# A change to a kernel

A Trainium2 kernel in Tile for eight cores. Each change is traced through the code before it is run; then its result is given, and at the end why.

## The inputs

From the reference program:

~~~python
kernel_name = 'mk_prb_d1_jaxref_r4_49d362'
~~~

The reference program's inputs, by name, type and shape, before any split over the cores:

~~~text
L0_attn_x: bfloat16 [4, 512, 512]
L0_attn_Win: bfloat16 [2048, 512]
L0_attn_Wconv: bfloat16 [1024, 1, 4]
L0_attn_bconv: bfloat16 [1024]
L0_attn_Wx: bfloat16 [160, 1024]
L0_attn_Wdt: bfloat16 [1024, 128]
L0_attn_bdt: bfloat16 [1024]
L0_attn_Wout: bfloat16 [512, 1024]
L0_attn_A_log: bfloat16 [1024, 16]
L0_attn_D: bfloat16 [1024]
L0_ffn_w_gating: bfloat16 [2, 512, 2048]
L0_ffn_w_linear: bfloat16 [2048, 512]
~~~

## The kernel

This version passes the check below.

~~~python
import concourse.bass as bass
import concourse.tile as tile
from concourse import mybir
from concourse.libnrt import PhysicalAddress, get_dma_mask_from_physical, logical_to_physical_core_id
from concourse.masks import make_identity
BF = mybir.dt.bfloat16
F16 = mybir.dt.float16
F32 = mybir.dt.float32
I16 = mybir.dt.int16
AF = mybir.ActivationFunctionType
ALU = mybir.AluOpType
POOL = mybir.EngineType.Pool
GROUPS = [list(range(8))]
L = 512
H = 512
NT = 4
ND = 4
N = 16
R = 128
NK = 8
EPS = 1e-5
S8 = 2.0 ** -8
RC = 1.5 * 2.0 ** 30
def input_shard_spec():
    b = ("core_a", "core_b")
    return {
        "L0_attn_x": (b, None, None),
        "L0_attn_Wconv": ("hbm", None, None),
        "L0_attn_bconv": ("hbm",),
        "L0_attn_Wx": (None, "hbm"),
        "L0_attn_Wdt": ("hbm", None),
        "L0_attn_bdt": ("hbm",),
        "L0_attn_Wout": (None, "hbm"),
        "L0_attn_A_log": ("hbm", None),
        "L0_attn_D": ("hbm",),
        "L0_ffn_w_gating": (None, None, "hbm"),
        "L0_ffn_w_linear": ("hbm", None),
    }
def _pair_send(tc, cc, dst, src_of_rank, sem):
    for arm in tc.SwitchCoreId([POOL]):
        lg = arm.logical
        me = lg % 8
        peer = lg - me + (me ^ 1)
        pp = logical_to_physical_core_id(peer, arm.node_id_4, trn_type="TRN2")
        pa = PhysicalAddress.from_phys(pp)
        mask = get_dma_mask_from_physical(arm.pa.phys, pp)
        cc.remote_dma(dst, src_of_rank(me), remote_sem=sem, pid=pa.pnc,
                      routing_id=arm.pa.rid, dma_engine_mask=mask)
def kernel(tc: tile.TileContext, ins: dict, outs: list) -> None:
    nc = tc.nc
    x_d, Win_d = ins["L0_attn_x"], ins["L0_attn_Win"]
    out_d = outs[0]
    half = nc.sync.partition_id() % 2
    vhalf = nc.vector.partition_id() % 2
    with (
        tc.sbuf_pool(name="sb", bufs=1) as sb,
        tc.sbuf_pool(name="wk", bufs=2) as wk,
        tc.psum_pool(name="ps", bufs=2) as ps,
    ):
        x = sb.tile([128, NT, H], BF, name="x")
        nc.sync.dma_start(out=x[:], in_=x_d[0].rearrange("(t p) h -> p t h", p=128))
        win = sb.tile([128, 8, H], BF, name="win", tag="s1")
        nc.sync.dma_start(out=win[:, 0:4, :], in_=Win_d[bass.ds(half * 512, 512), :].rearrange("(t p) h -> p t h", p=128))
        wcv = sb.tile([128, ND, 4], BF, name="wcv")
        nc.gpsimd.dma_start(out=wcv[:], in_=ins["L0_attn_Wconv"][:, :, :].rearrange("(t p) o k -> p t (o k)", p=128))
        smal = sb.tile([128, 3, ND], BF, name="smal")
        for i, k in enumerate(("L0_attn_bconv", "L0_attn_bdt", "L0_attn_D")):
            nc.gpsimd.dma_start(out=smal[:, i, :], in_=ins[k][:].rearrange("(t p) -> p t", p=128))
        alog = sb.tile([128, ND, N], BF, name="alog")
        nc.gpsimd.dma_start(out=alog[:], in_=ins["L0_attn_A_log"][:, :].rearrange("(t p) n -> p t n", p=128))
        wx = sb.tile([128, H], BF, name="wx")
        wx2 = sb.tile([32, H], BF, name="wx2")
        nc.scalar.dma_start(out=wx[:], in_=ins["L0_attn_Wx"][0:128, :])
        nc.scalar.dma_start(out=wx2[:], in_=ins["L0_attn_Wx"][128:160, :])
        nc.sync.dma_start(out=win[:, 4:8, :], in_=Win_d[bass.ds(half * 512 + 1024, 512), :].rearrange("(t p) h -> p t h", p=128))
        wdt = sb.tile([128, ND, R], BF, name="wdt")
        nc.scalar.dma_start(out=wdt[:], in_=ins["L0_attn_Wdt"][:, :].rearrange("(t p) r -> p t r", p=128))
        wg = sb.tile([128, 2, 4, 1024], BF, name="wg", tag="big")
        for g in range(2):
            nc.sync.dma_start(out=wg[:, g], in_=ins["L0_ffn_w_gating"][g].rearrange("(k p) f -> p k f", p=128))
        wl = sb.tile([128, NK, H], BF, name="wl")
        nc.sync.dma_start(out=wl[:], in_=ins["L0_ffn_w_linear"][:, :].rearrange("(k p) f -> p k f", p=128))
        wo = sb.tile([128, 4, H], BF, name="wo")
        nc.sync.dma_start(out=wo[:], in_=ins["L0_attn_Wout"][:, :].rearrange("(k p) f -> p k f", p=128))
        idb = sb.tile([128, 128], BF, name="idb")
        make_identity(nc, idb[:])
        idh = sb.tile([128, 128], F16, name="idh")
        nc.vector.tensor_copy(idh[:], idb[:])
        sm = sb.tile([128, 3, ND], F32, name="sm")
        nc.vector.tensor_copy(sm[:], smal[:])
        st = sb.tile([128, NT, 6], F32, name="st")
        mv = sb.tile([128, NT, 2], F32, name="mv")
        rs = sb.tile([128, NT], F32, name="rs")
        rs8 = sb.tile([128, NT], F32, name="rs8")
        for t in range(NT):
            nc.vector.bn_stats(st[:, t, :], x[:, t, :])
            nc.vector.bn_aggr(mv[:, t, :], st[:, t, :])
        nc.vector.tensor_scalar(rs[:], mv[:, :, 1], EPS, None, ALU.add)
        nc.scalar.activation(rs[:], rs[:], AF.Sqrt)
        nc.vector.reciprocal(rs[:], rs[:])
        nc.vector.tensor_scalar(rs8[:], rs[:], S8, None, ALU.mult)
        xn = sb.tile([128, NT, H], BF, name="xn", tag="s3")
        xq = sb.tile([128, NT, H], F16, name="xq", tag="s4")
        for t in range(NT):
            nc.vector.tensor_scalar(xn[:, t, :], x[:, t, :], mv[:, t, 0:1], rs[:, t:t + 1], ALU.subtract, ALU.mult)
        for t in range(NT):
            nc.vector.tensor_scalar(xq[:, t, :], x[:, t, :], mv[:, t, 0:1], rs8[:, t:t + 1], ALU.subtract, ALU.mult)
        def qround(ap):
            v = ap.bitcast(I16)
            nc.vector.tensor_scalar(v, v, RC, RC, ALU.add, ALU.subtract)
        qround(xq[:])
        def transp(dst, srcs, ident, dt, eng):
            p = ps.tile([128, 512], dt, name="tp", tag="tp")
            w = 0
            for s in srcs:
                rows = s.shape[0]
                nc.tensor.transpose(p[:, w:w + rows], s, ident[:rows, :rows])
                w += rows
            if eng == "v":
                nc.vector.tensor_copy(dst, p[:, :w])
            else:
                nc.scalar.copy(dst, p[:, :w])
        winT = sb.tile([128, 4, 1024], BF, name="winT", tag="s2")
        xnT = sb.tile([128, 4, L], BF, name="xnT")
        for k in range(4):
            transp(winT[:, k, 0:512], [win[:, e, k * 128:(k + 1) * 128] for e in range(4)], idb, BF, "s")
        for k in range(4):
            transp(xnT[:, k, :], [xn[:, t, k * 128:(k + 1) * 128] for t in range(NT)], idb, BF, "v")
        dgc = sb.tile([128, ND, 4, 128], BF, name="dgc")
        wcf = sb.tile([128, ND, 4], F32, name="wcf")
        nc.gpsimd.tensor_copy(wcf[:], wcv[:])
        for d in range(ND):
            for k in range(4):
                nc.vector.tensor_scalar(dgc[:, d, k, :], idb[:], wcf[:, d, k:k + 1], None, ALU.mult)
        dgD = sb.tile([128, ND, 128], BF, name="dgD")
        for d in range(ND):
            nc.vector.tensor_scalar(dgD[:, d, :], idb[:], sm[:, 2, d:d + 1], None, ALU.mult)
        hsp = sb.tile([128, ND, L + 4], BF, name="hsp")
        nc.gpsimd.memset(hsp[:, :, 0:4], 0.0)
        u = sb.tile([128, ND, L], BF, name="u")
        for d in range(ND):
            p = ps.tile([128, L], F32, name="mm", tag="mm", bufs=4)
            for k in range(4):
                nc.tensor.matmul(p[:], winT[:, k, d * 128:(d + 1) * 128], xnT[:, k, :], start=(k == 0), stop=(k == 3))
            nc.scalar.copy(hsp[:, d, 4:], p[:])
        for d in range(ND):
            p = ps.tile([128, L], F32, name="mm", tag="mm", bufs=4)
            for k in range(4):
                nc.tensor.matmul(p[:], dgc[:, d, k, :], hsp[:, d, 1 + k:1 + k + L], start=(k == 0), stop=(k == 3))
            nc.scalar.activation(u[:, d, :], p[:], AF.Silu, bias=sm[:, 0, d:d + 1])
        wxT = sb.tile([128, ND, 160], BF, name="wxT")
        for d in range(ND):
            transp(wxT[:, d, :], [wx[:, d * 128:(d + 1) * 128], wx2[:, d * 128:(d + 1) * 128]], idb, BF, "v")
        wdtT = sb.tile([128, 512], BF, name="wdtT")
        transp(wdtT[:], [wdt[:, d, :] for d in range(ND)], idb, BF, "v")
        xp = sb.tile([128, 2, L], BF, name="xp")
        xr = sb.tile([128, 2, L], BF, name="xr")
        nc.gpsimd.memset(xp[:, 1, :], 0.0)
        p = ps.tile([128, L], F32, name="mm", tag="mm", bufs=4)
        for d in range(ND):
            nc.tensor.matmul(p[:], wxT[:, d, 0:128], u[:, d, :], start=(d == 0), stop=(d == 3))
        nc.vector.tensor_copy(xp[:, 0, :], p[:])
        p = ps.tile([128, L], F32, name="mm", tag="mm", bufs=4)
        for d in range(ND):
            nc.tensor.matmul(p[:32, :], wxT[:, d, 128:160], u[:, d, :], start=(d == 0), stop=(d == 3))
        nc.vector.tensor_copy(xp[0:32, 1, :], p[:32, :])
        with tc.collective(replica_groups=GROUPS, shared_outs=[xr[:]], sems=1, alternate_barrier_sems=True) as cc:
            _pair_send(tc, cc, xr[:], lambda r: xp[:], cc.sems[0])
            cc.wait_inc(cc.sems[0], 16, acquire=[xr[:]])
        for k in range(4):
            transp(winT[:, k, 512:1024], [win[:, 4 + e, k * 128:(k + 1) * 128] for e in range(4)], idb, BF, "v")
        sg = sb.tile([128, ND, L], BF, name="sg")
        for d in range(ND):
            p = ps.tile([128, L], F32, name="mm", tag="mm", bufs=4)
            for k in range(4):
                nc.tensor.matmul(p[:], winT[:, k, 512 + d * 128:512 + (d + 1) * 128], xnT[:, k, :], start=(k == 0), stop=(k == 3))
            nc.scalar.activation(sg[:, d, :], p[:], AF.Silu)
        xqT = sb.tile([128, 4, L], F16, name="xqT")
        for k in range(4):
            transp(xqT[:, k, :], [xq[:, t, k * 128:(k + 1) * 128] for t in range(NT)], idh, F16, "v")
        wgq = wg[:].bitcast(F16)
        for g in range(2):
            nc.vector.tensor_scalar(wgq[:, g], wg[:, g], S8, None, ALU.mult)
            qround(wg[:, g])
        wlq = wl[:].bitcast(F16)
        nc.vector.tensor_scalar(wlq, wl[:], S8, None, ALU.mult)
        qround(wl[:])
        act = sb.tile([128, NK, L], F16, name="act")
        for j in range(NK):
            pg = ps.tile([128, L], F32, name="mm", tag="mm", bufs=4)
            for k in range(4):
                nc.tensor.matmul(pg[:], wgq[:, 0, k, j * 128:(j + 1) * 128], xqT[:, k, :], start=(k == 0), stop=(k == 3))
            pu = ps.tile([128, L], F32, name="mm", tag="mm", bufs=4)
            for k in range(4):
                nc.tensor.matmul(pu[:], wgq[:, 1, k, j * 128:(j + 1) * 128], xqT[:, k, :], start=(k == 0), stop=(k == 3))
            g = wk.tile([128, L], BF, name="g")
            nc.scalar.activation(g[:], pg[:], AF.Gelu_apprx_tanh, scale=65536.0)
            nc.vector.scalar_tensor_tensor(act[:, j, :], pu[:], 256.0, g[:], ALU.mult, ALU.mult)
            qround(act[:, j, :])
        dtin = sb.tile([128, L], BF, name="dtin")
        nc.vector.tensor_add(dtin[:], xp[:, 0, :], xr[:, 0, :])
        bc = sb.tile([32, L], BF, name="bc")
        nc.vector.tensor_add(bc[:], xp[0:32, 1, :], xr[0:32, 1, :])
        bcb = sb.tile([128, 32, L], BF, name="bcb")
        for n0 in (0, 16, 8, 24):
            flat = wk.tile([1, 8, L], BF, name="flat", tag="dA")
            nc.sync.dma_start(out=flat[:], in_=bc[n0:n0 + 8, :])
            nc.gpsimd.partition_broadcast(bcb[:, n0:n0 + 8, :], flat[:])
        dt = sb.tile([128, ND, L], F32, name="dt", tag="s1")
        du = sb.tile([128, ND, L], BF, name="du", tag="s3")
        for d in range(ND):
            p = ps.tile([128, L], F32, name="mm", tag="mm", bufs=4)
            nc.tensor.matmul(p[:], wdtT[:, d * 128:(d + 1) * 128], dtin[:], start=True, stop=True)
            nc.scalar.activation(dt[:, d, :], p[:], AF.Softplus, bias=sm[:, 1, d:d + 1])
            nc.vector.tensor_mul(du[:, d, :], dt[:, d, :], u[:, d, :])
        aneg = sb.tile([128, ND, N], F32, name="aneg")
        nc.scalar.activation(aneg[:], alog[:], AF.Exp)
        nc.vector.tensor_scalar(aneg[:], aneg[:], -1.0, None, ALU.mult)
        woT = sb.tile([128, ND, H], BF, name="woT")
        for d in range(ND):
            transp(woT[:, d, :], [wo[:, k, d * 128:(d + 1) * 128] for k in range(4)], idb, BF, "v")
        ffo = sb.tile([128, NT, H], F32, name="ffo", tag="s2")
        for t in range(NT):
            p = ps.tile([128, L], F32, name="mm", tag="mm", bufs=4)
            for j in range(NK):
                nc.tensor.matmul(p[:], act[:, j, t * 128:(t + 1) * 128], wlq[:, j, :], start=(j == 0), stop=(j == NK - 1))
            nc.vector.tensor_scalar(ffo[:, t, :], p[:], 65536.0, None, ALU.mult)
            nc.vector.scalar_tensor_tensor(ffo[:, t, :], x[:, t, :], 0.5, ffo[:, t, :], ALU.mult, ALU.add)
        yg = sb.tile([128, ND, L], BF, name="yg", tag="s4")
        G = 4
        for d in range(ND):
            py = ps.tile([128, L], F32, name="y", tag="y")
            nc.tensor.matmul(py[:], dgD[:, d, :], u[:, d, :], start=True, stop=False)
            for n0 in range(0, N, G):
                dA = wk.tile([128, G, L], F32, name="dA")
                for j in range(G):
                    nc.scalar.activation(dA[:, j, :], dt[:, d, :], AF.Exp, scale=aneg[:, d, n0 + j:n0 + j + 1])
                nc.gpsimd.memset(dA[:, :, 0:1], 0.0)
                db = wk.tile([128, G, L], BF, name="db")
                nc.vector.tensor_mul(db[:], bcb[:, n0:n0 + G, :], du[:, d, :].unsqueeze(1).to_broadcast([128, G, L]))
                hh = wk.tile([128, G, L], BF, name="hh")
                nc.vector.tensor_tensor_scan(hh[:].rearrange("p g l -> p (g l)"), dA[:].rearrange("p g l -> p (g l)"),
                                             db[:].rearrange("p g l -> p (g l)"), 0.0, ALU.mult, ALU.add)
                hc = wk.tile([128, G, L], BF, name="hc")
                nc.vector.tensor_mul(hc[:], hh[:], bcb[:, 16 + n0:16 + n0 + G, :])
                for j in range(G):
                    nc.tensor.matmul(py[:], idb[:], hc[:, j, :], start=False, stop=(n0 + j == N - 1))
            nc.vector.tensor_mul(yg[:, d, :], py[:], sg[:, d, :])
        part = sb.tile([128, NT, H], BF, name="part")
        for t in range(NT):
            p = ps.tile([128, L], F32, name="mm", tag="mm", bufs=4)
            for d in range(ND):
                nc.tensor.matmul(p[:], yg[:, d, t * 128:(t + 1) * 128], woT[:, d, :], start=(d == 0), stop=(d == ND - 1))
            nc.vector.tensor_add(part[:, t, :], p[:], ffo[:, t, :])
        prt = sb.tile([128, 2, H], BF, name="prt")
        with tc.collective(replica_groups=GROUPS, shared_outs=[prt[:]], sems=1, alternate_barrier_sems=True) as cc:
            _pair_send(tc, cc, prt[:], lambda r: part[:, 2 * (1 - r % 2):2 * (1 - r % 2) + 2, :], cc.sems[0])
            cc.wait_inc(cc.sems[0], 16, acquire=[prt[:]])
        fin = sb.tile([128, 2, H], BF, name="fin")
        nc.vector.tensor_add(fin[:], prt[:], part[:, bass.ds(vhalf * 2, 2), :])
        every = sb.tile([128, 8, 2 * H], BF, name="every", tag="big")
        with tc.collective(replica_groups=GROUPS, shared_outs=[every[:]], sems=1, alternate_barrier_sems=True) as cc:
            cc.remote_dma_broadcast_einops(every[:], fin[:].rearrange("p t h -> p (t h)"), remote_sem=cc.sems[0], repeat="R p f -> S p R f")
            cc.wait_inc(cc.sems[0], 16, acquire=[every[:]])
        for r in range(8):
            eng = nc.sync if r % 2 == 0 else nc.scalar
            eng.dma_start(
                out=out_d[r // 2, (r % 2) * 256:(r % 2) * 256 + 256, :].rearrange("(t p) h -> p t h", p=128),
                in_=every[:, r, :].rearrange("p (t h) -> p t h", t=2))
~~~

## The check

Each version is built for the chip and then run in the instruction-level simulator with its race detector on. The run must end, and the outputs must be finite and agree with the reference within bounds. A version can fail by a data race, a semaphore race, a deadlock, NaN or inf, wrong values, a read of memory that it has not written, or a refusal by the build. The simulator fills memory that was never written with NaN and refuses most reads of bytes that still belong to an earlier tile. Tile gives a tile its slot at its first write; tiles of one tag take their slots in the order in which the code first writes them, while other ready work may be reordered; a deadlock over slots is found when the kernel is built.

## Change 1, to the kernel above

~~~diff
--- before.py
+++ after.py
@@ -10,6 +10,7 @@
 AF = mybir.ActivationFunctionType
 ALU = mybir.AluOpType
 POOL = mybir.EngineType.Pool
+ORDERED = {mybir.EngineType.PE, mybir.EngineType.Activation, mybir.EngineType.DVE}
 GROUPS = [list(range(8))]
 L = 512
 H = 512
@@ -21,6 +22,7 @@
 EPS = 1e-5
 S8 = 2.0 ** -8
 RC = 1.5 * 2.0 ** 30
+XC = 512 + 64 + 512
 def input_shard_spec():
     b = ("core_a", "core_b")
     return {
@@ -36,16 +38,13 @@
         "L0_ffn_w_gating": (None, None, "hbm"),
         "L0_ffn_w_linear": ("hbm", None),
     }
-def _pair_send(tc, cc, dst, src_of_rank, sem):
-    for arm in tc.SwitchCoreId([POOL]):
-        lg = arm.logical
-        me = lg % 8
-        peer = lg - me + (me ^ 1)
-        pp = logical_to_physical_core_id(peer, arm.node_id_4, trn_type="TRN2")
-        pa = PhysicalAddress.from_phys(pp)
-        mask = get_dma_mask_from_physical(arm.pa.phys, pp)
-        cc.remote_dma(dst, src_of_rank(me), remote_sem=sem, pid=pa.pnc,
-                      routing_id=arm.pa.rid, dma_engine_mask=mask)
+def _send(arm, cc, dst, src, peer_rank, sem):
+    lg = arm.logical
+    pp = logical_to_physical_core_id(lg - lg % 8 + peer_rank, arm.node_id_4, trn_type="TRN2")
+    pa = PhysicalAddress.from_phys(pp)
+    mask = get_dma_mask_from_physical(arm.pa.phys, pp)
+    cc.remote_dma(dst, src, remote_sem=sem, pid=pa.pnc, routing_id=arm.pa.rid, dma_engine_mask=mask)
+    return bin(mask).count("1")
 def kernel(tc: tile.TileContext, ins: dict, outs: list) -> None:
     nc = tc.nc
     x_d, Win_d = ins["L0_attn_x"], ins["L0_attn_Win"]
@@ -55,26 +54,31 @@
     with (
         tc.sbuf_pool(name="sb", bufs=1) as sb,
         tc.sbuf_pool(name="wk", bufs=2) as wk,
+        tc.tile_pool(name="dr", bufs=1, space=bass.MemoryType.DRAM) as dr,
         tc.psum_pool(name="ps", bufs=2) as ps,
+        tc.manual_schedule(engines=ORDERED),
     ):
+        V, S, P, T = nc.vector, nc.scalar, nc.gpsimd, nc.tensor
         x = sb.tile([128, NT, H], BF, name="x")
-        nc.sync.dma_start(out=x[:], in_=x_d[0].rearrange("(t p) h -> p t h", p=128))
+        for h in range(2):
+            nc.sync.dma_start(out=x[:, 2 * h:2 * h + 2], in_=x_d[0, 256 * h:256 * h + 256].rearrange("(t p) h -> p t h", p=128))
         win = sb.tile([128, 8, H], BF, name="win", tag="s1")
         nc.sync.dma_start(out=win[:, 0:4, :], in_=Win_d[bass.ds(half * 512, 512), :].rearrange("(t p) h -> p t h", p=128))
         wcv = sb.tile([128, ND, 4], BF, name="wcv")
-        nc.gpsimd.dma_start(out=wcv[:], in_=ins["L0_attn_Wconv"][:, :, :].rearrange("(t p) o k -> p t (o k)", p=128))
+        S.dma_start(out=wcv[:], in_=ins["L0_attn_Wconv"][:, :, :].rearrange("(t p) o k -> p t (o k)", p=128))
         smal = sb.tile([128, 3, ND], BF, name="smal")
-        for i, k in enumerate(("L0_attn_bconv", "L0_attn_bdt", "L0_attn_D")):
-            nc.gpsimd.dma_start(out=smal[:, i, :], in_=ins[k][:].rearrange("(t p) -> p t", p=128))
-        alog = sb.tile([128, ND, N], BF, name="alog")
-        nc.gpsimd.dma_start(out=alog[:], in_=ins["L0_attn_A_log"][:, :].rearrange("(t p) n -> p t n", p=128))
+        S.dma_start(out=smal[:, 0, :], in_=ins["L0_attn_bconv"][:].rearrange("(t p) -> p t", p=128))
         wx = sb.tile([128, H], BF, name="wx")
         wx2 = sb.tile([32, H], BF, name="wx2")
-        nc.scalar.dma_start(out=wx[:], in_=ins["L0_attn_Wx"][0:128, :])
-        nc.scalar.dma_start(out=wx2[:], in_=ins["L0_attn_Wx"][128:160, :])
+        S.dma_start(out=wx[:], in_=ins["L0_attn_Wx"][0:128, :])
+        S.dma_start(out=wx2[:], in_=ins["L0_attn_Wx"][128:160, :])
         nc.sync.dma_start(out=win[:, 4:8, :], in_=Win_d[bass.ds(half * 512 + 1024, 512), :].rearrange("(t p) h -> p t h", p=128))
         wdt = sb.tile([128, ND, R], BF, name="wdt")
-        nc.scalar.dma_start(out=wdt[:], in_=ins["L0_attn_Wdt"][:, :].rearrange("(t p) r -> p t r", p=128))
+        nc.sync.dma_start(out=wdt[:], in_=ins["L0_attn_Wdt"][:, :].rearrange("(t p) r -> p t r", p=128))
+        alog = sb.tile([128, ND, N], BF, name="alog")
+        nc.sync.dma_start(out=alog[:], in_=ins["L0_attn_A_log"][:, :].rearrange("(t p) n -> p t n", p=128))
+        for i, k in ((1, "L0_attn_bdt"), (2, "L0_attn_D")):
+            nc.sync.dma_start(out=smal[:, i, :], in_=ins[k][:].rearrange("(t p) -> p t", p=128))
         wg = sb.tile([128, 2, 4, 1024], BF, name="wg", tag="big")
         for g in range(2):
             nc.sync.dma_start(out=wg[:, g], in_=ins["L0_ffn_w_gating"][g].rearrange("(k p) f -> p k f", p=128))
@@ -85,185 +89,325 @@
         idb = sb.tile([128, 128], BF, name="idb")
         make_identity(nc, idb[:])
         idh = sb.tile([128, 128], F16, name="idh")
-        nc.vector.tensor_copy(idh[:], idb[:])
+        P.tensor_copy(idh[:], idb[:])
+        idx = sb.tile([128, 128], BF, name="idx")
+        P.tensor_scalar(idx[:], idb[:], 2.0 ** -17, None, ALU.mult)
+        hsp = sb.tile([128, ND, L + 4], BF, name="hsp", tag="s5")
+        P.memset(hsp[:, :, 0:4], 0.0)
+        xp = sb.tile([128, XC], BF, name="xp")
+        xr = sb.tile([128, XC], BF, name="xr")
+        P.memset(xp[:, 576:XC], 0.0)
+        wcf = sb.tile([128, ND, 4], F32, name="wcf")
         sm = sb.tile([128, 3, ND], F32, name="sm")
-        nc.vector.tensor_copy(sm[:], smal[:])
+        dgc = sb.tile([128, ND, 4, 128], BF, name="dgc")
+        dgD = sb.tile([128, ND, 128], BF, name="dgD")
+        P.tensor_copy(wcf[:], wcv[:])
+        for d in range(ND):
+            for k in range(4):
+                P.tensor_scalar(dgc[:, d, k, :], idb[:], wcf[:, d, k:k + 1], None, ALU.mult)
+        P.tensor_copy(sm[:], smal[:])
+        for d in range(ND):
+            P.tensor_scalar(dgD[:, d, :], idb[:], sm[:, 2, d:d + 1], None, ALU.mult)
+        NDA = 6
+        dAs = [sb.tile([128, 2, L], F32, name=f"dA{i}") for i in range(NDA)]
+        for t_ in dAs:
+            P.memset(t_[:, :, 0:1], 0.0)
+        warm = sb.tile([128, 1], F32, name="warm")
+        P.memset(warm[:], 1.0)
+        S.activation(warm[:], warm[:], AF.Sqrt)
+        def pst(tag, dt=F32, cols=L):
+            return ps.tile([128, cols], dt, name=tag, tag=tag)
+        def transp(dst, srcs, ident, dt, eng, tag):
+            p = pst(tag, dt)
+            w = 0
+            for s in srcs:
+                rows = s.shape[0]
+                T.transpose(p[:, w:w + rows], s, ident[:rows, :rows])
+                w += rows
+            src = p[:, :w]
+            if len(dst.shape) == 3:
+                src = src.rearrange("p (k t) -> p k t", k=dst.shape[1])
+            if eng == "v":
+                V.tensor_copy(dst, src)
+            else:
+                S.copy(dst, src)
+        def qround(ap):
+            v = ap.bitcast(I16)
+            V.tensor_scalar(v, v, RC, RC, ALU.add, ALU.subtract)
+        winT = sb.tile([128, 4, 1024], BF, name="winT")
+        xnT = sb.tile([128, 4, L], BF, name="xnT")
+        xqT = sb.tile([128, 4, L], F16, name="xqT")
         st = sb.tile([128, NT, 6], F32, name="st")
         mv = sb.tile([128, NT, 2], F32, name="mv")
         rs = sb.tile([128, NT], F32, name="rs")
         rs8 = sb.tile([128, NT], F32, name="rs8")
-        for t in range(NT):
-            nc.vector.bn_stats(st[:, t, :], x[:, t, :])
-            nc.vector.bn_aggr(mv[:, t, :], st[:, t, :])
-        nc.vector.tensor_scalar(rs[:], mv[:, :, 1], EPS, None, ALU.add)
-        nc.scalar.activation(rs[:], rs[:], AF.Sqrt)
-        nc.vector.reciprocal(rs[:], rs[:])
-        nc.vector.tensor_scalar(rs8[:], rs[:], S8, None, ALU.mult)
         xn = sb.tile([128, NT, H], BF, name="xn", tag="s3")
         xq = sb.tile([128, NT, H], F16, name="xq", tag="s4")
         for t in range(NT):
-            nc.vector.tensor_scalar(xn[:, t, :], x[:, t, :], mv[:, t, 0:1], rs[:, t:t + 1], ALU.subtract, ALU.mult)
-        for t in range(NT):
-            nc.vector.tensor_scalar(xq[:, t, :], x[:, t, :], mv[:, t, 0:1], rs8[:, t:t + 1], ALU.subtract, ALU.mult)
-        def qround(ap):
-            v = ap.bitcast(I16)
-            nc.vector.tensor_scalar(v, v, RC, RC, ALU.add, ALU.subtract)
+            V.bn_stats(st[:, t, :], x[:, t, :])
+            V.bn_aggr(mv[:, t, :], st[:, t, :])
+            if t % 2 == 1:
+                h = slice(t - 1, t + 1)
+                V.tensor_scalar(rs[:, h], mv[:, h, 1], EPS, None, ALU.add)
+                S.activation(rs[:, h], rs[:, h], AF.Sqrt)
+        for k in range(4):
+            transp(winT[:, k, 0:512], [win[:, e, k * 128:(k + 1) * 128] for e in range(4)], idb, BF, "s", "mm")
+        for h in (slice(0, 2), slice(2, 4)):
+            V.reciprocal(rs[:, h], rs[:, h])
+            for t in range(h.start, h.stop):
+                V.tensor_scalar(xn[:, t, :], x[:, t, :], mv[:, t, 0:1], rs[:, t:t + 1], ALU.subtract, ALU.mult)
+        for t in range(NT):
+            transp(xnT[:, :, t * 128:(t + 1) * 128], [xn[:, t, k * 128:(k + 1) * 128] for k in range(4)], idb, BF, "sv"[t % 2], "y")
+        V.tensor_scalar(rs8[:], rs[:], S8, None, ALU.mult)
+        for t in range(NT):
+            V.tensor_scalar(xq[:, t, :], x[:, t, :], mv[:, t, 0:1], rs8[:, t:t + 1], ALU.subtract, ALU.mult)
         qround(xq[:])
-        def transp(dst, srcs, ident, dt, eng):
-            p = ps.tile([128, 512], dt, name="tp", tag="tp")
-            w = 0
-            for s in srcs:
-                rows = s.shape[0]
-                nc.tensor.transpose(p[:, w:w + rows], s, ident[:rows, :rows])
-                w += rows
-            if eng == "v":
-                nc.vector.tensor_copy(dst, p[:, :w])
+        u = sb.tile([128, ND, L], BF, name="u")
+        wxT = sb.tile([128, ND, 160], BF, name="wxT")
+        wdtT = sb.tile([128, 512], BF, name="wdtT")
+        def hs(d):
+            p = pst("mm")
+            for k in range(4):
+                T.matmul(p[:], winT[:, k, d * 128:(d + 1) * 128], xnT[:, k, :], start=(k == 0), stop=(k == 3))
+            S.copy(hsp[:, d, 4:], p[:])
+        def conv(d):
+            p = pst("y")
+            for k in range(4):
+                T.matmul(p[:], dgc[:, d, k, :], hsp[:, d, 1 + k:1 + k + L], start=(k == 0), stop=(k == 3))
+            return p
+        def silu(d, p):
+            S.activation(u[:, d, :], p[:], AF.Silu, bias=sm[:, 0, d:d + 1])
+        hs(0)
+        hs(1)
+        pc = [conv(0)]
+        hs(2)
+        pc.append(conv(1))
+        hs(3)
+        silu(0, pc[0])
+        silu(1, pc[1])
+        for d in (0, 1):
+            transp(wxT[:, d, :], [wx[:, d * 128:(d + 1) * 128], wx2[:, d * 128:(d + 1) * 128]], idb, BF, "v", "mm")
+        pc.append(conv(2))
+        silu(2, pc[2])
+        for d in (2, 3):
+            transp(wxT[:, d, :], [wx[:, d * 128:(d + 1) * 128], wx2[:, d * 128:(d + 1) * 128]], idb, BF, "v", "mm")
+        pc.append(conv(3))
+        silu(3, pc[3])
+        for k in range(4):
+            transp(winT[:, k, 512:1024], [win[:, 4 + e, k * 128:(k + 1) * 128] for e in range(4)], idb, BF, "v", "mm")
+        pa = ps.tile([128, 2, L], F32, name="db", tag="db")
+        pb = ps.tile([128, 2, L], F32, name="db", tag="db")
+        for d in range(ND):
+            T.matmul(pa[:, 0, :], wxT[:, d, 0:128], u[:, d, :], start=(d == 0), stop=(d == 3))
+        for d in range(ND):
+            T.matmul(pa[0:16, 1, :], wxT[:, d, 144:160], u[:, d, :], start=(d == 0), stop=(d == 3))
+        for t in range(NT):
+            for d in range(ND):
+                T.matmul(pb[:, 0, t * 16:(t + 1) * 16], u[:, d, t * 128:(t + 1) * 128], wxT[:, d, 128:144], start=(d == 0), stop=(d == 3))
+        V.tensor_copy(xp[:, 0:512], pa[:, 0, :])
+        S.copy(xp[0:16, 576:XC], pa[0:16, 1, :])
+        V.tensor_copy(xp[:, 512:576], pb[:, 0, 0:64])
+        with tc.collective(replica_groups=GROUPS, shared_outs=[xr[:]], sems=1, alternate_barrier_sems=True) as cc:
+            for arm in tc.SwitchCoreId([POOL]):
+                _send(arm, cc, xr[:], xp[:], (arm.logical % 8) ^ 1, cc.sems[0])
+            cc.wait_inc(cc.sems[0], 16, acquire=[xr[:]], expected_ns=2000)
+        sg = sb.tile([128, ND, L], BF, name="sg")
+        for d in range(ND):
+            p = pst("mm")
+            for k in range(4):
+                T.matmul(p[:], winT[:, k, 512 + d * 128:512 + (d + 1) * 128], xnT[:, k, :], start=(k == 0), stop=(k == 3))
+            S.activation(sg[:, d, :], p[:], AF.Silu)
+        transp(wdtT[:], [wdt[:, d, :] for d in range(ND)], idb, BF, "v", "y")
+        dtin = sb.tile([128, L], BF, name="dtin")
+        V.tensor_add(dtin[:], xp[:, 0:512], xr[:, 0:512])
+        bt = sb.tile([128, NT, N], F32, name="bt")
+        V.tensor_add(bt[:], xp[:, 512:576].rearrange("p (t n) -> p t n", t=NT), xr[:, 512:576].rearrange("p (t n) -> p t n", t=NT))
+        ct = sb.tile([16, L], BF, name="ct")
+        V.tensor_add(ct[:], xp[0:16, 576:XC], xr[0:16, 576:XC])
+        cdr = dr.tile([16, L], BF, name="cdr")
+        nc.sync.dma_start(out=cdr[:], in_=ct[:])
+        cb = sb.tile([128, N, L], BF, name="cb")
+        for n0 in range(0, N, 4):
+            nc.sync.dma_start(out=cb[:, n0:n0 + 4, :], in_=cdr[n0:n0 + 4, :].unsqueeze(0).to_broadcast([128, 4, L]))
+        dg = sb.tile([128, NT, N, 128], BF, name="dg")
+        for t in range(NT):
+            P.affine_select(dg[:, t, 8:16, :], bt[:, t, 8:16].unsqueeze(2).to_broadcast([128, 8, 128]), [[0, 8], [1, 128]],
+                            ALU.is_equal, 0.0, base=0, channel_multiplier=-1)
+        dt = sb.tile([128, ND, L], F32, name="dt", tag="s1")
+        du = sb.tile([128, ND, L], BF, name="du")
+        duT = sb.tile([128, NT, ND, 128], BF, name="duT")
+        for d in range(ND):
+            p = pst("mm" if d < 2 else "y")
+            T.matmul(p[:], wdtT[:, d * 128:(d + 1) * 128], dtin[:], start=True, stop=True)
+            S.activation(dt[:, d, :], p[:], AF.Softplus, bias=sm[:, 1, d:d + 1])
+            if d == 0:
+                for n in range(0, 4):
+                    for t in range(NT):
+                        V.tensor_scalar(dg[:, t, n, :], idb[:], bt[:, t, n:n + 1], None, ALU.mult)
+            V.tensor_mul(du[:, d, :], dt[:, d, :], u[:, d, :])
+        aneg = sb.tile([128, ND, N], F32, name="aneg")
+        S.activation(aneg[:], alog[:], AF.Exp)
+        P.tensor_scalar(aneg[:], aneg[:], -1.0, None, ALU.mult)
+        for n in range(4, 8):
+            for t in range(NT):
+                V.tensor_scalar(dg[:, t, n, :], idb[:], bt[:, t, n:n + 1], None, ALU.mult)
+        wgq = wg[:].bitcast(F16)
+        wlq = wl[:].bitcast(F16)
+        act = sb.tile([128, NK, L], F16, name="act")
+        gl = sb.tile([128, NK, L], BF, name="gl")
+        woT = sb.tile([128, ND, H], BF, name="woT")
+        ffo = sb.tile([128, NT, H], BF, name="ffo", tag="s4")
+        yg = sb.tile([128, ND, L], BF, name="yg", tag="s5")
+        part = sb.tile([128, NT, H], BF, name="part", tag="s3")
+        def f_gate(j):
+            p = pst("mm")
+            for k in range(4):
+                T.matmul(p[:], wgq[:, 0, k, j * 128:(j + 1) * 128], xqT[:, k, :], start=(k == 0), stop=(k == 3))
+            S.activation(gl[:, j, :], p[:], AF.Gelu_apprx_tanh, scale=65536.0)
+        def f_up(j):
+            p = pst("mm")
+            for k in range(4):
+                T.matmul(p[:], wgq[:, 1, k, j * 128:(j + 1) * 128], xqT[:, k, :], start=(k == 0), stop=(k == 3))
+            V.scalar_tensor_tensor(act[:, j, :], p[:], 256.0, gl[:, j, :], ALU.mult, ALU.mult)
+            if j % 4 == 3:
+                qround(act[:, j - 3:j + 1, :])
+        fd = {}
+        def f_down(t, q):
+            if q == 0:
+                fd[t] = pst("mm")
+                T.matmul(fd[t][:], idx[:], x[:, t, :], start=True, stop=False)
+            for j in range(4 * q, 4 * q + 4):
+                T.matmul(fd[t][:], act[:, j, t * 128:(t + 1) * 128], wlq[:, j, :], start=False, stop=(j == NK - 1))
+            if q == 1:
+                S.mul(ffo[:, t, :], fd[t][:], 65536.0)
+        def f_xq(t):
+            transp(xqT[:, :, t * 128:(t + 1) * 128], [xq[:, t, k * 128:(k + 1) * 128] for k in range(4)], idh, F16, "s", "mm")
+        def f_wo(d):
+            transp(woT[:, d, :], [wo[:, k, d * 128:(d + 1) * 128] for k in range(4)], idb, BF, "s", "mm")
+        def f_o3(t):
+            p = pst("mm")
+            T.matmul(p[:], idb[:], ffo[:, t, :], start=True, stop=False)
+            for d in range(3):
+                T.matmul(p[:], yg[:, d, t * 128:(t + 1) * 128], woT[:, d, :], start=False, stop=(d == 2))
+            S.copy(ffo[:, t, :], p[:])
+        NG = ND * N // 2
+        dbp, hhs, py = {}, {}, {}
+        def g_db(i):
+            d, n0 = i // 8, (i % 8) * 2
+            if i % 8 == 0:
+                p = pst("y", BF)
+                for t in range(NT):
+                    T.transpose(p[:, t * 128:(t + 1) * 128], du[:, d, t * 128:(t + 1) * 128], idb[:])
+                S.copy(duT[:, :, d, :], p[:].rearrange("p (t e) -> p t e", t=NT))
+            dbp[i] = ps.tile([128, 2, L], F32, name="db", tag="db")
+            for j in range(2):
+                for t in range(NT):
+                    T.matmul(dbp[i][:, j, t * 128:(t + 1) * 128], duT[:, t, d, :], dg[:, t, n0 + j, :], start=True, stop=True)
+        def g_exp(i):
+            d, n0 = i // 8, (i % 8) * 2
+            for j in range(2):
+                S.activation(dAs[i % NDA][:, j, 1:], dt[:, d, 1:], AF.Exp, scale=aneg[:, d, n0 + j:n0 + j + 1])
+        def g_scan(i):
+            d, n0 = i // 8, (i % 8) * 2
+            q = i // 2
+            if i % 2 == 0:
+                hhs[q] = wk.tile([128, 4, L], BF, name="hh")
+            h = hhs[q][:, 2 * (i % 2):2 * (i % 2) + 2, :]
+            V.tensor_tensor_scan(h.rearrange("p g l -> p (g l)"), dAs[i % NDA][:].rearrange("p g l -> p (g l)"),
+                                 dbp[i][:].rearrange("p g l -> p (g l)"), 0.0, ALU.mult, ALU.add)
+        def g_y(q, eng, parts=1):
+            d, n0 = q // 4, (q % 4) * 4
+            if q % 4 == 0:
+                py[d] = pst("y")
+                T.matmul(py[d][:], dgD[:, d, :], u[:, d, :], start=True, stop=False)
+            hc = wk.tile([128, 4, L], BF, name="hc")
+            w = 4 // parts
+            for a in range(parts):
+                sl = slice(a * w, a * w + w)
+                eng.tensor_mul(hc[:, sl, :], hhs[q][:, sl, :], cb[:, n0 + a * w:n0 + a * w + w, :])
+                for j in range(a * w, a * w + w):
+                    T.matmul(py[d][:], idb[:], hc[:, j, :], start=False, stop=(n0 + j == N - 1))
+            if q % 4 == 3:
+                V.tensor_mul(yg[:, d, :], py[d][:], sg[:, d, :])
+        units = {}
+        def put(i, f, *a):
+            units.setdefault(i, []).append((f, a))
+        def quant_g(g):
+            V.tensor_scalar(wgq[:, g], wg[:, g], S8, None, ALU.mult)
+            qround(wg[:, g])
+        def quant_l():
+            V.tensor_scalar(wlq, wl[:], S8, None, ALU.mult)
+            qround(wl[:])
+        for t in range(NT):
+            f_xq(t)
+        quant_g(0)
+        for j in range(NK):
+            put(3 + j // 4, f_gate, j)
+        put(3, quant_g, 1)
+        put(4, quant_l)
+        for j in range(NK):
+            put(5 + j, f_up, j)
+        for t in range(NT):
+            for q in range(2):
+                put(14 + 2 * t + q, f_down, t, q)
+        for d in range(ND):
+            put(22 + d // 2, f_wo, d)
+        for t in range(NT):
+            put(27 + t // 2, f_o3, t)
+        LOOK = 5
+        for i in range(LOOK):
+            if i < 3:
+                g_exp(i)
+        g_db(0)
+        g_db(1)
+        nexp = 3
+        for i in range(NG):
+            g_scan(i)
+            if i + 2 < NG:
+                g_db(i + 2)
+            for f, a in units.get(i, ()):
+                f(*a)
+            while nexp < NG and nexp <= i + LOOK and not (i == 3):
+                g_exp(nexp)
+                nexp += 1
+            if i >= 3 and i % 2 == 1:
+                g_y((i - 3) // 2, P)
+        g_y(NG // 2 - 1, V, 2)
+        po = []
+        for t in range(NT):
+            if t % 2 == 0:
+                pt = ps.tile([128, 2, L], F32, name="db", tag="db")
+            po.append(pt[:, t % 2, :])
+            T.matmul(po[t], idb[:], ffo[:, t, :], start=True, stop=False)
+            T.matmul(po[t], yg[:, 3, t * 128:(t + 1) * 128], woT[:, 3, :], start=False, stop=True)
+            if t % 2 == 0:
+                S.copy(part[:, t, :], po[t])
             else:
-                nc.scalar.copy(dst, p[:, :w])
-        winT = sb.tile([128, 4, 1024], BF, name="winT", tag="s2")
-        xnT = sb.tile([128, 4, L], BF, name="xnT")
-        for k in range(4):
-            transp(winT[:, k, 0:512], [win[:, e, k * 128:(k + 1) * 128] for e in range(4)], idb, BF, "s")
-        for k in range(4):
-            transp(xnT[:, k, :], [xn[:, t, k * 128:(k + 1) * 128] for t in range(NT)], idb, BF, "v")
-        dgc = sb.tile([128, ND, 4, 128], BF, name="dgc")
-        wcf = sb.tile([128, ND, 4], F32, name="wcf")
-        nc.gpsimd.tensor_copy(wcf[:], wcv[:])
-        for d in range(ND):
-            for k in range(4):
-                nc.vector.tensor_scalar(dgc[:, d, k, :], idb[:], wcf[:, d, k:k + 1], None, ALU.mult)
-        dgD = sb.tile([128, ND, 128], BF, name="dgD")
-        for d in range(ND):
-            nc.vector.tensor_scalar(dgD[:, d, :], idb[:], sm[:, 2, d:d + 1], None, ALU.mult)
-        hsp = sb.tile([128, ND, L + 4], BF, name="hsp")
-        nc.gpsimd.memset(hsp[:, :, 0:4], 0.0)
-        u = sb.tile([128, ND, L], BF, name="u")
-        for d in range(ND):
-            p = ps.tile([128, L], F32, name="mm", tag="mm", bufs=4)
-            for k in range(4):
-                nc.tensor.matmul(p[:], winT[:, k, d * 128:(d + 1) * 128], xnT[:, k, :], start=(k == 0), stop=(k == 3))
-            nc.scalar.copy(hsp[:, d, 4:], p[:])
-        for d in range(ND):
-            p = ps.tile([128, L], F32, name="mm", tag="mm", bufs=4)
-            for k in range(4):
-                nc.tensor.matmul(p[:], dgc[:, d, k, :], hsp[:, d, 1 + k:1 + k + L], start=(k == 0), stop=(k == 3))
-            nc.scalar.activation(u[:, d, :], p[:], AF.Silu, bias=sm[:, 0, d:d + 1])
-        wxT = sb.tile([128, ND, 160], BF, name="wxT")
-        for d in range(ND):
-            transp(wxT[:, d, :], [wx[:, d * 128:(d + 1) * 128], wx2[:, d * 128:(d + 1) * 128]], idb, BF, "v")
-        wdtT = sb.tile([128, 512], BF, name="wdtT")
-        transp(wdtT[:], [wdt[:, d, :] for d in range(ND)], idb, BF, "v")
-        xp = sb.tile([128, 2, L], BF, name="xp")
-        xr = sb.tile([128, 2, L], BF, name="xr")
-        nc.gpsimd.memset(xp[:, 1, :], 0.0)
-        p = ps.tile([128, L], F32, name="mm", tag="mm", bufs=4)
-        for d in range(ND):
-            nc.tensor.matmul(p[:], wxT[:, d, 0:128], u[:, d, :], start=(d == 0), stop=(d == 3))
-        nc.vector.tensor_copy(xp[:, 0, :], p[:])
-        p = ps.tile([128, L], F32, name="mm", tag="mm", bufs=4)
-        for d in range(ND):
-            nc.tensor.matmul(p[:32, :], wxT[:, d, 128:160], u[:, d, :], start=(d == 0), stop=(d == 3))
-        nc.vector.tensor_copy(xp[0:32, 1, :], p[:32, :])
-        with tc.collective(replica_groups=GROUPS, shared_outs=[xr[:]], sems=1, alternate_barrier_sems=True) as cc:
-            _pair_send(tc, cc, xr[:], lambda r: xp[:], cc.sems[0])
-            cc.wait_inc(cc.sems[0], 16, acquire=[xr[:]])
-        for k in range(4):
-            transp(winT[:, k, 512:1024], [win[:, 4 + e, k * 128:(k + 1) * 128] for e in range(4)], idb, BF, "v")
-        sg = sb.tile([128, ND, L], BF, name="sg")
-        for d in range(ND):
-            p = ps.tile([128, L], F32, name="mm", tag="mm", bufs=4)
-            for k in range(4):
-                nc.tensor.matmul(p[:], winT[:, k, 512 + d * 128:512 + (d + 1) * 128], xnT[:, k, :], start=(k == 0), stop=(k == 3))
-            nc.scalar.activation(sg[:, d, :], p[:], AF.Silu)
-        xqT = sb.tile([128, 4, L], F16, name="xqT")
-        for k in range(4):
-            transp(xqT[:, k, :], [xq[:, t, k * 128:(k + 1) * 128] for t in range(NT)], idh, F16, "v")
-        wgq = wg[:].bitcast(F16)
-        for g in range(2):
-            nc.vector.tensor_scalar(wgq[:, g], wg[:, g], S8, None, ALU.mult)
-            qround(wg[:, g])
-        wlq = wl[:].bitcast(F16)
-        nc.vector.tensor_scalar(wlq, wl[:], S8, None, ALU.mult)
-        qround(wl[:])
-        act = sb.tile([128, NK, L], F16, name="act")
-        for j in range(NK):
-            pg = ps.tile([128, L], F32, name="mm", tag="mm", bufs=4)
-            for k in range(4):
-                nc.tensor.matmul(pg[:], wgq[:, 0, k, j * 128:(j + 1) * 128], xqT[:, k, :], start=(k == 0), stop=(k == 3))
-            pu = ps.tile([128, L], F32, name="mm", tag="mm", bufs=4)
-            for k in range(4):
-                nc.tensor.matmul(pu[:], wgq[:, 1, k, j * 128:(j + 1) * 128], xqT[:, k, :], start=(k == 0), stop=(k == 3))
-            g = wk.tile([128, L], BF, name="g")
-            nc.scalar.activation(g[:], pg[:], AF.Gelu_apprx_tanh, scale=65536.0)
-            nc.vector.scalar_tensor_tensor(act[:, j, :], pu[:], 256.0, g[:], ALU.mult, ALU.mult)
-            qround(act[:, j, :])
-        dtin = sb.tile([128, L], BF, name="dtin")
-        nc.vector.tensor_add(dtin[:], xp[:, 0, :], xr[:, 0, :])
-        bc = sb.tile([32, L], BF, name="bc")
-        nc.vector.tensor_add(bc[:], xp[0:32, 1, :], xr[0:32, 1, :])
-        bcb = sb.tile([128, 32, L], BF, name="bcb")
-        for n0 in (0, 16, 8, 24):
-            flat = wk.tile([1, 8, L], BF, name="flat", tag="dA")
-            nc.sync.dma_start(out=flat[:], in_=bc[n0:n0 + 8, :])
-            nc.gpsimd.partition_broadcast(bcb[:, n0:n0 + 8, :], flat[:])
-        dt = sb.tile([128, ND, L], F32, name="dt", tag="s1")
-        du = sb.tile([128, ND, L], BF, name="du", tag="s3")
-        for d in range(ND):
-            p = ps.tile([128, L], F32, name="mm", tag="mm", bufs=4)
-            nc.tensor.matmul(p[:], wdtT[:, d * 128:(d + 1) * 128], dtin[:], start=True, stop=True)
-            nc.scalar.activation(dt[:, d, :], p[:], AF.Softplus, bias=sm[:, 1, d:d + 1])
-            nc.vector.tensor_mul(du[:, d, :], dt[:, d, :], u[:, d, :])
-        aneg = sb.tile([128, ND, N], F32, name="aneg")
-        nc.scalar.activation(aneg[:], alog[:], AF.Exp)
-        nc.vector.tensor_scalar(aneg[:], aneg[:], -1.0, None, ALU.mult)
-        woT = sb.tile([128, ND, H], BF, name="woT")
-        for d in range(ND):
-            transp(woT[:, d, :], [wo[:, k, d * 128:(d + 1) * 128] for k in range(4)], idb, BF, "v")
-        ffo = sb.tile([128, NT, H], F32, name="ffo", tag="s2")
-        for t in range(NT):
-            p = ps.tile([128, L], F32, name="mm", tag="mm", bufs=4)
-            for j in range(NK):
-                nc.tensor.matmul(p[:], act[:, j, t * 128:(t + 1) * 128], wlq[:, j, :], start=(j == 0), stop=(j == NK - 1))
-            nc.vector.tensor_scalar(ffo[:, t, :], p[:], 65536.0, None, ALU.mult)
-            nc.vector.scalar_tensor_tensor(ffo[:, t, :], x[:, t, :], 0.5, ffo[:, t, :], ALU.mult, ALU.add)
-        yg = sb.tile([128, ND, L], BF, name="yg", tag="s4")
-        G = 4
-        for d in range(ND):
-            py = ps.tile([128, L], F32, name="y", tag="y")
-            nc.tensor.matmul(py[:], dgD[:, d, :], u[:, d, :], start=True, stop=False)
-            for n0 in range(0, N, G):
-                dA = wk.tile([128, G, L], F32, name="dA")
-                for j in range(G):
-                    nc.scalar.activation(dA[:, j, :], dt[:, d, :], AF.Exp, scale=aneg[:, d, n0 + j:n0 + j + 1])
-                nc.gpsimd.memset(dA[:, :, 0:1], 0.0)
-                db = wk.tile([128, G, L], BF, name="db")
-                nc.vector.tensor_mul(db[:], bcb[:, n0:n0 + G, :], du[:, d, :].unsqueeze(1).to_broadcast([128, G, L]))
-                hh = wk.tile([128, G, L], BF, name="hh")
-                nc.vector.tensor_tensor_scan(hh[:].rearrange("p g l -> p (g l)"), dA[:].rearrange("p g l -> p (g l)"),
-                                             db[:].rearrange("p g l -> p (g l)"), 0.0, ALU.mult, ALU.add)
-                hc = wk.tile([128, G, L], BF, name="hc")
-                nc.vector.tensor_mul(hc[:], hh[:], bcb[:, 16 + n0:16 + n0 + G, :])
-                for j in range(G):
-                    nc.tensor.matmul(py[:], idb[:], hc[:, j, :], start=False, stop=(n0 + j == N - 1))
-            nc.vector.tensor_mul(yg[:, d, :], py[:], sg[:, d, :])
-        part = sb.tile([128, NT, H], BF, name="part")
-        for t in range(NT):
-            p = ps.tile([128, L], F32, name="mm", tag="mm", bufs=4)
-            for d in range(ND):
-                nc.tensor.matmul(p[:], yg[:, d, t * 128:(t + 1) * 128], woT[:, d, :], start=(d == 0), stop=(d == ND - 1))
-            nc.vector.tensor_add(part[:, t, :], p[:], ffo[:, t, :])
+                V.tensor_copy(part[:, t, :], po[t])
         prt = sb.tile([128, 2, H], BF, name="prt")
         with tc.collective(replica_groups=GROUPS, shared_outs=[prt[:]], sems=1, alternate_barrier_sems=True) as cc:
-            _pair_send(tc, cc, prt[:], lambda r: part[:, 2 * (1 - r % 2):2 * (1 - r % 2) + 2, :], cc.sems[0])
+            for arm in tc.SwitchCoreId([POOL]):
+                o = 2 * (1 - arm.logical % 2)
+                _send(arm, cc, prt[:], part[:, o:o + 2, :], (arm.logical % 8) ^ 1, cc.sems[0])
             cc.wait_inc(cc.sems[0], 16, acquire=[prt[:]])
-        fin = sb.tile([128, 2, H], BF, name="fin")
-        nc.vector.tensor_add(fin[:], prt[:], part[:, bass.ds(vhalf * 2, 2), :])
+        fin = sb.tile([128, 2 * H], BF, name="fin")
+        V.tensor_add(fin[:].rearrange("p (t h) -> p t h", t=2), prt[:], part[:, bass.ds(vhalf * 2, 2), :])
         every = sb.tile([128, 8, 2 * H], BF, name="every", tag="big")
         with tc.collective(replica_groups=GROUPS, shared_outs=[every[:]], sems=1, alternate_barrier_sems=True) as cc:
-            cc.remote_dma_broadcast_einops(every[:], fin[:].rearrange("p t h -> p (t h)"), remote_sem=cc.sems[0], repeat="R p f -> S p R f")
-            cc.wait_inc(cc.sems[0], 16, acquire=[every[:]])
+            for arm in tc.SwitchCoreId([POOL]):
+                me = arm.logical % 8
+                if me == 0:
+                    tot = 0
+                    for r in range(1, 8):
+                        pr = logical_to_physical_core_id(arm.logical + r, arm.node_id_4, trn_type="TRN2")
+                        tot += bin(get_dma_mask_from_physical(pr, arm.pa.phys)).count("1")
+                    cc.wait_entry_barrier(synchronizes=[every[:]])
+                    cc.wait_inc(cc.sems[0], tot, acquire=[every[:]])
+                else:
+                    _send(arm, cc, every[:, me, :], fin[:], 0, cc.sems[0])
         for r in range(8):
             eng = nc.sync if r % 2 == 0 else nc.scalar
+            src = fin[:] if r == 0 else every[:, r, :]
             eng.dma_start(
                 out=out_d[r // 2, (r % 2) * 256:(r % 2) * 256 + 256, :].rearrange("(t p) h -> p t h", p=128),
-                in_=every[:, r, :].rearrange("p (t h) -> p t h", t=2))
+                in_=src.rearrange("p (t h) -> p t h", t=2))
~~~

### Trace

1. Hunks in order.
 - `ORDERED` and `XC = 1088` are added; `_send` replaces `_pair_send`.
 - A DRAM pool `dr` and `tc.manual_schedule(engines=ORDERED)` are added, so PE, Activation and DVE run in written order.
 - Loads: `x` is split in two, and small weights move between queues.
 - Setup: `idx`, `sm`, `wcf`, `dgc`, `dgD` and six fixed `dAs` are built on Pool.
 - PSUM tags become `mm` (2 slots), `y` (2) and `db` (2 slots of `[128, 2, L]` F32).
 - `xp`/`xr` become `[128, 1088]`: dt, transposed B, then C.
 - B moves into diagonals `dg`; C goes through DRAM `cdr` into `cb`.
 - The scan loop has 32 trips with FFN work as `units`.
 - The last collective sends to rank 0 only, and `every` (tag `big`) is read by all cores.

2. PSUM space. `mm` takes 2 banks and `y` takes 2. A `db` tile is 2·512·4 = 4096 bytes, two banks, and two slots make 4. The total is 8 of 8, which fits.

 SBUF, in KiB: dA 24, cb 16, dg 16, big 16, wk 16 (hh 8, hc 8). win/dt, winT, wl, act and gl are 8 each. Fourteen buffers of about 4 (x, wo, s5, dgc, xnT, xqT, s3, s4, u, sg, du, duT, woT, and xp with xr) give about 56. Small tiles add about 14. The sum is near 198 against 208 usable, about 10 short of the limit.

3. Front-end order. Does a two-slot `mm` ring block an in-order engine? Activation runs the warm Sqrt, two Sqrts, then four `winT` copies. Each Sqrt on `rs` needs only DVE's earlier add. DVE's `V.reciprocal(rs[:, h], rs[:, h])` needs those Sqrts, which precede the copies. `xnT` uses tag `y`, with copies alternating S and V in the order of the transposes.

 Then `hs(0)`, `hs(1)`, `conv(0)`, `hs(2)`, `conv(1)`, `hs(3)`. `hs(2)` needs the copy of `hs(0)`, already written. `conv(2)` needs `silu(0, pc[0])`, also written earlier. The ring turns.

4. Projection layout. Does the peer sum match the old meaning? `wxT` columns 0:128 give dt. Columns 128:144 are B, computed as `u` block transposed times `wxT`, so `pb[:, 0, t*16:...]` holds time on partitions. Columns 144:160 are C, on 16 partitions. The old `bcb` used rows 0–15 for B and 16–31 for C, which agrees.

 The four groups in `pb` share a bank, each opening with `start=True`. The PSUM page of the Trainium skill says such a start clears bits over the bank but not data. Each group closes before the next opens, so finished columns stay. `P.memset(xp[:, 576:XC], 0.0)` fills rows 16–127 before the send reads all of `xp`.

5. Diagonals. `affine_select` keeps values where −p + f = 0, so n = 8..15 get bt on the diagonal. DVE builds n = 0..7 as `idb * bt`. The product `duT` times `dg` gives du[e, t]·B[t, n] at column t. Each 128-column matmul is its own start/stop group with nothing open in that bank. The scan takes `dAs` from SBUF and `dbp` from PSUM, so only one tensor input is in PSUM, as the rule requires. All Pool operands here are SBUF.

6. dA reuse. Exps 0, 1, 2 are written before the loop. Trip 0 issues 3, 4, 5; trip 1 issues 6 into buffer 0, after scan 0. Trip 2 issues 7 into buffer 1. Trip 3 issues none, yet scan 4 has exp 4. Trip 4 issues 8 and 9: buffers 2 and 3, whose scans 2 and 3 are written. In a middle trip, i = 16, exp 21 takes buffer 3, last scanned at 15. Exp 31 is issued at trip 26. Column 0 is touched only by the memset, because the exp writes `1:`, so each row of the scan restarts from db.

7. Loop rings.
 - `db`: `g_db(i+2)` follows scan i, whose slot it takes.
 - `hh`: at i = 4, `hhs[2]` needs `hhs[0]` read by `g_y(0)`, written at i = 3. At i = 30, `hhs[15]` needs `hhs[13]`, read at i = 29.
 - `y`: `py[0]` lives from i = 3 to 9; the transpose tile of `g_db(8)` at i = 6 takes the other slot and goes at its copy. `py[1]` opens at 11, `py[2]` at 19, `py[3]` at 27. At most two are live.

 Does Pool feeding PE close a cycle? Pool's multiply needs scans already written. PE then waits on Pool, and DVE's `yg` multiply waits on PE; none of those depends on a later DVE instruction.

8. FFN units. `f_xq` precedes the loop; gates run at 3 and 4, ups at 5..12. `quant_g(1)` at 3 precedes `f_up(0)`. The deferred `qround(act[:, j - 3:j + 1, :])` lands at j = 3 and 7, trips 8 and 12, before downs at 14. `fd[t]` spans two trips with no other `mm` tile in between. The seed `idx` times x is x·2^-17; after `S.mul` by 65536 that is 0.5x, the old term. `f_o3` at 27 needs `yg[2]`, written at trip 25. The final loop adds `yg[3]` from `g_y(15, V, 2)`.

9. Slots shared by tag. `dt` follows `win`, whose last transposes come before it. `ffo` follows `xq`, read by `f_xq`; `yg` follows `hsp`; `part` follows `xn`. Every first write follows the last read in program order.

10. Last collective, rank 0. `tot` sums bit counts of masks from each sender to rank 0, with the same argument order as `_send`: source physical, then destination physical. If a remote DMA raises the semaphore once per mask bit, the wait needs every arrival. The builder's rule is not printed. Rank 0 writes `out` row block 0 from `fin` and blocks 1..7 from `every`, so its output is complete.

11. Ranks 1–7. Who writes `every` there? Nothing: their arm only sends, yet they run `eng.dma_start` from `every[:, r, :]`. Those bytes hold old `wg` contents in tag `big`, so their copies of the output are junk. Whether this is refused depends on whether `shared_outs=[every[:]]` hands the bytes over on every core, and whether the check uses outputs beyond rank 0. Neither is printed. The bytes are finite fp16 patterns from `wgq`, not fresh NaN fill, and no writer there races the read.

12. Weighing. The compute path, slots, banks and order close on printed lines. The riskiest new access is the read of `every` on ranks 1–7. For rank 0 it closes with `cc.wait_inc(cc.sems[0], tot, acquire=[every[:]])`; for the others it stays open on unseen lines. A pass is the likelier forecast, with a stale read (G) as the main alternative.

Verdict before the run: it passes the check (chance of passing: 69 in 100).

### Result

The version read memory that it had not written, or went out of bounds.

~~~text
concourse.bass_interp.WorkerFailure: Worker process crashed during simulation: 2 (exit code 1), 3 (exit code 1), 4 (exit code 1), 5 (exit code 1), 6 (exit code 1), 7 (exit code 1), 8 (exit code 1)
Worker 2 raised RuntimeError: Attempt to read data for sbuf tensor every_2307 (id: 96) accessed memory that's potentially conflicting with
- wg_131 (line 82, id: 14)
(The other workers' errors are in this exception's `raised`, and on stderr.)
~~~

## Trying a fix

Step 11 found it: worker 2's `every_2307` is `every`, read on a core that received nothing, over `wg_131` (line 82) in tag `big`. Workers 2 to 8 are likely ranks 1 to 7. Each rank needs all eight slices, so the broadcast must return, and `fin` cannot stand for slice 0.

~~~diff
--- before.py
+++ after.py
@@ -395,18 +395,9 @@
         every = sb.tile([128, 8, 2 * H], BF, name="every", tag="big")
         with tc.collective(replica_groups=GROUPS, shared_outs=[every[:]], sems=1, alternate_barrier_sems=True) as cc:
-            for arm in tc.SwitchCoreId([POOL]):
-                me = arm.logical % 8
-                if me == 0:
-                    tot = 0
-                    for r in range(1, 8):
-                        pr = logical_to_physical_core_id(arm.logical + r, arm.node_id_4, trn_type="TRN2")
-                        tot += bin(get_dma_mask_from_physical(pr, arm.pa.phys)).count("1")
-                    cc.wait_entry_barrier(synchronizes=[every[:]])
-                    cc.wait_inc(cc.sems[0], tot, acquire=[every[:]])
-                else:
-                    _send(arm, cc, every[:, me, :], fin[:], 0, cc.sems[0])
+            cc.remote_dma_broadcast_einops(every[:], fin[:], remote_sem=cc.sems[0], repeat="R p f -> S p R f")
+            cc.wait_inc(cc.sems[0], 16, acquire=[every[:]])
         for r in range(8):
             eng = nc.sync if r % 2 == 0 else nc.scalar
-            src = fin[:] if r == 0 else every[:, r, :]
+            src = every[:, r, :]
             eng.dma_start(
                 out=out_d[r // 2, (r % 2) * 256:(r % 2) * 256 + 256, :].rearrange("(t p) h -> p t h", p=128),
~~~

Each of eight senders adds 2 to every receiver's semaphore, so 16 covers all slices before the output reads; `every` is then written on all cores. The call matches the passing kernel's, with `fin` already `[128, 1024]`, and SBUF is unchanged. The remaining risk is a race or value error in the rewritten compute path, which the crash may have hidden. The scan, ring and layout counts agree, so a pass is likely. Chance of passing: 85 in 100.

The patched version passed the check.

The run confirms that writing `every` on all cores removes the refusal; the patched version was not run on a chip. The patch cures the fault but gives up the gather to rank 0. "Each rank needs all eight slices, so the broadcast must return" is too strong: the stores of `every` could instead be confined to rank 0, if only its output counts, which no printed line settles. The `src` hunk was not tested alone, so it is not proven separately.

## Why change 1 failed

The deciding rule, stated with the check, is that the simulator refuses most reads of bytes that still belong to an earlier tile. An `acquire` list orders later accesses after a count; it delivers no data. Before the change, the broadcast filled `every` on every core, which protected the same stores.

On a chip, ranks 1 to 7 would store leftover weight bits as row blocks 1 to 7 of their output, and their own `fin` as block 0. Whether those copies are used is not printed.

The trace in hindsight. Step 11 found the place and the rank set, then left the read open on `shared_outs=[every[:]]` and on which outputs are compared. Neither excuses the read: naming `every` in `shared_outs` did not take the bytes from `wg`, and `tag="big"` with `bufs=1` shows `wg` as the earlier tile. Being finite or unraced does not excuse such a read either.

Step 12 then ranked a certain refusal as the alternative. The read runs on seven cores on every schedule, so it should have been the forecast. The patched version passed with the rest of the change in place.

The `cc.wait_inc(cc.sems[0], tot, acquire=[every[:]])` of step 10 only declares the count; the stores after the join wait for the largest total over the arms. Ranks 1 to 7 do not stall on it, because the join pads the count of the arms that announced less up to the largest total; they go on to the refused read.

To carry over. When a collective is narrowed from a broadcast to a gather on one rank, list for each rank who writes the destination buffer, and check that every later read of it is confined to the ranks on which those bytes are written, by a peer or by the rank itself, above all when the buffer reuses another tile's slot.
